# A change to a kernel

A Trainium2 kernel in raw Bass. Each change is traced through the code before it is run; then its result is given, and at the end why.

## The inputs

From the reference program:

~~~python
kernel_name = 'mk_flamingo_gated_d4_seqx_r8_dc3a0c'
~~~

The reference program's inputs, by name, type and shape:

~~~text
x: float32 [8, 128, 128]
ctx_1024: float32 [8, 128, 128]
_lenS2: int32 [8]
mask_BxSxS2_bf0: bool [8, 128, 128]
mask_BxSxS2_ik0: int32 [8, 128, 128]
g_xattn: float32 [4]
g_ffn: float32 [4]
L0_xattn_Wq: float32 [16, 64, 128]
L0_xattn_Wk: float32 [16, 64, 128]
L0_xattn_Wv: float32 [16, 64, 128]
L0_xattn_Wo: float32 [128, 1024]
L0_ffn_w_gate: float32 [512, 128]
L0_ffn_w_up: float32 [512, 128]
L0_ffn_w_down: float32 [128, 512]
L1_xattn_w_q: float32 [128, 128]
L1_xattn_w_k: float32 [128, 128]
L1_xattn_w_v: float32 [128, 128]
L1_xattn_w_o: float32 [128, 128]
L1_xattn_b_o: float32 [128]
L1_ffn_Wg: float32 [128, 8]
L1_ffn_W1: float32 [8, 128, 512]
L1_ffn_b1: float32 [8, 512]
L1_ffn_W2: float32 [8, 512, 128]
L1_ffn_b2: float32 [8, 128]
L2_xattn_W: float32 [128, 128]
L2_xattn_b: float32 [128]
L2_ffn_W_fc: float32 [512, 128]
L2_ffn_ln_w: float32 [512]
L2_ffn_ln_b: float32 [512]
L2_ffn_W_proj: float32 [128, 512]
L3_xattn_w_q: float32 [128, 128]
L3_xattn_b_q: float32 [128]
L3_xattn_w_k: float32 [128, 128]
L3_xattn_b_k: float32 [128]
L3_xattn_w_v: float32 [128, 128]
L3_xattn_b_v: float32 [128]
L3_xattn_w_o: float32 [128, 128]
L3_xattn_b_o: float32 [128]
L3_ffn_norm1_w: float32 [128]
L3_ffn_w1: float32 [512, 128]
L3_ffn_act_scale: float32 [1]
L3_ffn_act_bias: float32 [1]
L3_ffn_norm2_w: float32 [512]
L3_ffn_w2: float32 [128, 512]
~~~

## The kernel

This version passes the check below. Parts that the changes do not touch are left out, as marked.

~~~python
from contextlib import ExitStack
import concourse.bass as bass
from concourse import mybir
F32 = mybir.dt.float32
BF16 = mybir.dt.bfloat16
I32 = mybir.dt.int32
U8 = mybir.dt.uint8
U32 = mybir.dt.uint32
ALU = mybir.AluOpType
ACT = mybir.ActivationFunctionType
AX = mybir.AxisListType
P = 128
B = 8
N = B * P
H = 16
DK0 = 64
DK = P // H
GH = 4
G = H // GH
VW = DK + 1
VW0 = DK0 + 1
F = 512
FT = F // P
NE = 8
# ... lines 25 to 27 left out
SP_ = -(-CAP // SC)
SLOT = SC * SP_
REGION = N
NEG = -1e30
MAGIC = 1.5 * 2 ** 23
# ... lines 33 to 44 left out
TERNARY = ["gateT", "upT", "downT", "fcT", "projT", "w1T", "w2T"]
class Item:
    def __init__(self, b, rep):
        self.b, self.rep, self.k = b, rep, rep % 2
    def back(self, n):
        return Item(self.b - n, self.rep - n) if self.rep - n >= 0 else None
class Event:
    def __init__(self, sem, per, base):
        self.sem, self.per, self.base = sem, per, base
# ... lines 54 to 66 left out
def walk(eng, plan, stages, before={}, after={}, run=lambda layer, fn, it, *args: fn(it, *args)):
    def stage(layer, s, loop, lag, fn, *args):
        rep = s - lag
# ... lines 70 to 75 left out
    def slot(layer, s, entries, loop=None):
# ... lines 77 to 82 left out
    def single(layer, s, loop=None):
# ... lines 84 to 106 left out
EXPERT_BUFS = 5
A0, F0, A1, ROUTE, MOE, A2, F2, A3, F3 = range(9)
LAG = [3, 2, 3, 2, 3, 3, 3, 3, 3]
KIND = ["att", "ffn", "att", "route", "moe", "att_2", "ffn_2", "att", "ffn"]
SIDE = [0, 1, 0, 1, None, 2, 3, 0, 1]
# ... lines 112 to 114 left out
def build(nc, packs, rows_d, mask0_d, mask1_d, lens_d, experts_d, xrows_d, yrows_d, out_d):
    with ExitStack() as ctx:
        def sb(name, shape, dt=F32):
            return ctx.enter_context(nc.sbuf_tensor(name, shape, dt))
        def sem(name):
            return ctx.enter_context(nc.semaphore(name))
# ... lines 121 to 129 left out
        col = {}
        packed = []
        for n, pack in enumerate(PACKS):
# ... lines 133 to 135 left out
            for name, w in pack.items():
                col[name] = tile[:, at:at + w]
                at += w
        x_sb = col["x"].rearrange("p (b d) -> p b d", b=B)
        ctxT = col["ctxT"].rearrange("p (b t) -> p b t", b=B)
        ctx_tok = col["ctx"].rearrange("p (b d) -> p b d", b=B)
        ident = col["ident"]
        ones = col["ones"]
# ... lines 144 to 146 left out
        tanh_g = sb("tanh_g", [P, 8])
# ... lines 148 to 167 left out
        qz = sb("qz", [P, 2, F])
# ... lines 169 to 189 left out
        hid_f2, hT_f2 = qT[:, :, 0:F], qT[:, :, F:2 * F]
        prob = sb("prob", [P, 2, F])
        probT = sb("probT", [P, 2, F])
# ... lines 193 to 197 left out
        minus_magic = sb("minus_magic", [P, 1])[:, 0:1]
        xm = sb("xm", [P, 2, P])
        xqT = sb("xqT", [P, 2, P], BF16)
        qs = sb("qs", [P, 2, 8])
        hs = sb("hs", [P, 2, 8])
        hid = sb("hid", [P, 2, F])
        hid2 = sb("hid2", [P, 2, F])
        sg = sb("sg", [P, 2, F])
        hqT = sb("hqT", [P, 2, F], BF16)
        tern = {n: sb(f"t_{n}", [P, F], F32 if n in ("fcT", "projT") else BF16) for n in TERNARY}
        tmp_t = sb("tmp_t", [P, 2, F])
        asum = sb("asum", [P, len(TERNARY)])
        wmean = sb("wmean", [P, len(TERNARY)])
        winv = sb("winv", [P, len(TERNARY)])
        projw = sb("projw", [P, F])
# ... lines 213 to 226 left out
        k4 = {A1: moe_rows[:, :].rearrange("p (n f) -> p n f", f=F), A3: kz[:, :, :].rearrange("p k (n f) -> p (k n) f", f=F)}
        K4_BUFS = {A1: NE * SC * P // F, A3: B}
# ... lines 229 to 232 left out
        hT = kz[:, :, :].rearrange("p k (t n) -> p k t n", t=FT)[:, :, :, 0:SLOT]
        bank = [ctx.enter_context(nc.psum_tensor(f"bank{i}", [P, 512], F32)) for i in range(8)]
        S_BANK, T_BANK, O_BANK, R_BANK = (0, 1), (2, 3), (4, 5), (6, 7)
        KV_BANK = (T_BANK + O_BANK, S_BANK + T_BANK)
# ... lines 237 to 239 left out
        lens_loaded, kv_loaded = sem("lens_loaded"), sem("kv_loaded")
        ctx_loaded = [sem(f"ctx_loaded{n}") for n in range(2)]
        expert_loaded = [sem(f"expert_loaded{e}") for e in range(NE)]
        rows_clear, rows_zeroed = sem("rows_clear"), sem("rows_zeroed")
        scattered = sem("scattered")
        x_loaded = [sem(f"x_loaded{e}") for e in range(NE)]
        y_stored = [sem(f"y_stored{k}") for k in range(2)]
        y_fetched = [sem(f"y_fetched{b}") for b in range(B)]
        stored = sem("stored")
        pool_const = sem("pool_const")
        tern_dve = sem("tern_dve")
        kv_pe = sem("kv_pe")
# ... lines 252 to 257 stand in the diff
        fold_dve = sem("fold_dve")
        fold_pe = sem("fold_pe")
        crow_clear = sem("crow_clear")
        route_dve = sem("route_dve")
        route_act = sem("route_act")
        att = dict(ln=3, rs=2, xt=1, xt_sb=1, scores=G, shifted=2 * G, probs=G, probsT=G, probsT_sb=G, pv=G, y=1, resid=1)
        ffn = dict(ln=3, rs=2, xt=1, xt_sb=1, ht=1, ht_sb=1, y=1, resid=1)
        E = {
            A0: events(A0, **att, kps=2, k_sb=2, qps=2, q_sb=2, vps=2, v_sb=2, norm=2 * G, ot=2, ot_sb=2),
            F0: events(F0, **ffn, gate=1, up=1, tanh=1, gate_sb=1, up_sb=1, quant=5, hid=7),
            A1: events(A1, **att, q=1, q_sb=G, k4=1, norm=2, ot=1, ot_sb=1),
            ROUTE: events(ROUTE, ln=3, rs=2, xt=1, xt_sb=1, logits=1, lg=4, before=1, places=1, row=2),
            MOE: events(MOE, xt=1, xt_sb=1, h=FT, gelu=FT, y=1, yt_sb=1, yb=1, y_sb=2),
            A2: events(A2, sum=2, ln=3, rs=2, xt=1, xt_sb=1, scores=1, shift=2, probs=1, probsT=1, probsT_sb=1, pv=1,
                       norm=2, ot=1, ot_sb=1, y=1, resid=1),
            F2: events(F2, **ffn, up=1, gelu=1, hid=3, rs_hid=2),
            A3: events(A3, **att, q=1, q_sb=G, k4=1, norm=2, ot=1, ot_sb=1),
            F3: events(F3, **ffn, quant=8, rq=2, up=1, relu=1, squared=1, biased=1, sumsq=1, hw=1, rh=2, hq=7),
        }
        emptied = {
# ... lines 278 to 282 left out
            (F0, "xt"): ("xt_sb", 1), (F0, "gate"): ("gate_sb", 1), (F0, "up"): ("up_sb", 1), (F0, "ht"): ("ht_sb", 1),
            (F0, "y"): ("resid", 1),
            (F3, "xt"): ("xt_sb", 1), (F3, "up"): ("relu", 1), (F3, "ht"): ("ht_sb", 1), (F3, "y"): ("resid", 1),
            (F2, "xt"): ("xt_sb", 1), (F2, "up"): ("gelu", 1), (F2, "ht"): ("ht_sb", 1), (F2, "y"): ("resid", 1),
# ... lines 287 to 299 left out
        for t in range(FT):
            emptied[MOE, f"h{t}"] = ("gelu", t + 1)
        def wait(eng, layer, name, item, j=None):
            if item is not None:
                ev = E[layer][name]
                eng.wait_ge(ev.sem, ev.at(item, j))
        def bank_of_xt(layer):
            return S_BANK[0] if layer == A2 else R_BANK[0]
        def mine_of(layer):
            return slice(P, 2 * P) if layer == A2 else slice(0, P)
        bank_of_up = {F0: T_BANK[1], F2: T_BANK[1], F3: T_BANK[1]}
        bank_of_ht = {F0: T_BANK[1], F2: T_BANK[0], F3: T_BANK[0]}
# ... lines 312 to 314 left out
        def _(sp):
            end = sum(PACK_FIRST.values()) - 4 * P
            x_at, ctx_at = end - 2 * N, end - N
            def load_first(lo, hi, done):
                sp.dma_start(packed[0][:, lo:hi], packs[0][:, lo:hi]).then_inc(done, 16)
            load_first(0, x_at + 2 * P, loaded[0])
            load_first(ctx_at, ctx_at + 2 * P, ctx_loaded[0])
            def load_att0(n):
                part = slice(H * DK0 * n, H * DK0 * n + H * DK0)
                sp.dma_start(packed[1][:, part], packs[1][:, part]).then_inc(att0_loaded[n], 16)
# ... lines 325 to 370 left out
        def _(pool):
# ... lines 372 to 378 left out
            pool.tensor_copy(identb[:, :], ident).then_inc(pool_const, 1)
# ... lines 380 to 382 left out
            def masks():
                pool.wait_ge(loaded[2], 16)
                pool.tensor_copy(utrib[:, :], col["utri"]).then_inc(pool_const, 1)
                pool.wait_ge(mask1_loaded, 16)
                pool.tensor_scalar(neg1[:, :, :], mask1_i32[:, :, :], 0.0, NEG, ALU.is_equal, ALU.mult).then_inc(pool_const, 1)
# ... lines 388 to 390 left out
                pool.tensor_scalar(qneg[:, :], lens_f[:, :], col["piota"], NEG, ALU.is_le, ALU.mult).then_inc(pool_const, 1)
                pool.wait_ge(pool_const, 7)
                for b in range(B):
                    pool.tensor_scalar(neg2[:, b, :], col["kiota"], lens_f[:, b:b + 1], qneg[:, b:b + 1], ALU.is_ge,
                                       ALU.mult).then_inc(pool_const, 1)
            def inverse_root(it, layer, name, out, src, scale, eps):
                ev = E[layer][name]
                pool.tensor_scalar(out, src, scale, eps, ALU.mult, ALU.add).then_inc(ev.sem, 1)
                pool.wait_ge(ev.sem, ev.at(it, 1))
                pool.tensor_tensor(out, out, minus_half, ALU.pow).then_inc(ev.sem, 1)
            def rs(it, layer):
                wait(pool, layer, "ln", it, 2)
                inverse_root(it, layer, "rs", rstd[SIDE[layer]][:, it.k, 0:1], mv[SIDE[layer]][:, it.k, 1:2], 1.0, LN_EPS)
            def rs_hid(it):
# ... lines 405 to 413 stand in the diff
            def mask_keys(it, layer, kT):
                if it.rep == 0:
                    pool.wait_ge(kv_act, 2 if layer == A1 else 6)
                    if layer == A1:
                        pool.wait_ge(rows_zeroed, 48)
                    else:
                        wait(pool, MOE, "y", Item(NE - 1, NE - 1))
                n = K4_BUFS[layer]
                wait(pool, layer, "scores", it.back(n))
                pool.tensor_tensor(k4[layer][:, it.b % n, :].rearrange("p (h t) -> p h t", h=GH),
                                   kT[:, bass.ds(it.b, 1), :].to_broadcast([P, GH, P]),
                                   col["hmask"].rearrange("p (h a) -> p h a", a=1).to_broadcast([P, GH, P]),
                                   ALU.mult).then_inc(E[layer]["k4"].sem, 1)
# ... lines 427 to 446 left out
            stages = {
# ... lines 448 to 454 left out
                F3: [[None, None, None],
                     [(0, rs, F3), (0, rms, 'quant', 1, qs, P, 'rq'), None],
                     [None, None, None],
                     [(1, weigh), (1, rms, 'sumsq', 1, hs, F, 'rh'), None]],
# ... lines 459 to 461 left out
        def _(act):
            def evac(dst, src, layer, name, **kw):
                act.activation(dst, src, ACT.Identity if kw else ACT.Copy, **kw).then_inc(E[layer][name].sem, 1)
            def xt_sb(it, layer):
                wait(act, layer, "xt", it)
                evac(xnT[SIDE[layer]][:, it.k, :], bank[bank_of_xt(layer)][:, 0:P], layer, "xt_sb")
            def exps(it, layer, g):
                wait(act, layer, "shifted", it, 2 * g + 2)
                act.activation(prob[:, g % 2, :], prob[:, g % 2, :], ACT.Exp,
                               scale=float(DK0 if layer == A0 else DK) ** -0.5).then_inc(E[layer]["probs"].sem, 1)
            def probsT_sb(it, layer, g):
                wait(act, layer, "probsT", it, g + 1)
                evac(probT[:, g % 2, :], bank[T_BANK[g % 2]][:, :], layer, "probsT_sb")
            def k_sb(it, c):
                wait(act, A0, "kps", it, c + 1)
                evac(kz[:, it.k, 512 * c:512 * c + 512], bank[R_BANK[AT0[f"k{c}"]]][:, :], A0, "k_sb")
            def q_sb0(it, c):
                wait(act, A0, "qps", it, c + 1)
                evac(qT[:, it.k, 512 * c:512 * c + 512], bank[R_BANK[AT0[f"q{c}"]]][:, :], A0, "q_sb")
            def q_sb(it, layer):
                wait(act, layer, "q", it)
                for g in range(G):
                    mine = slice(GH * DK * g, GH * DK * g + GH * DK)
                    kw = dict(bias=col["bq_3"][mine]) if layer == A3 else {}
                    evac(qz[mine, it.k, P * g:P * g + P], bank[R_BANK[1]][mine, 0:P], layer, "q_sb", **kw)
            def ot_sb(it, layer):
                wait(act, layer, "ot", it)
                evac(oT[:, it.k, mine_of(layer)], bank[R_BANK[0]][:, 0:P], layer, "ot_sb")
            def exps2(it):
                wait(act, A2, "scores", it)
                wait(act, A2, "shift", it)
                act.activation(prob2[:, it.k, :], bank[S_BANK[1]][:, 0:P], ACT.Exp, bias=mx2[:, it.k, 1:2],
                               scale=float(P) ** -0.5, accum_out=rden2[:, it.k, 1:2]).then_inc(E[A2]["probs"].sem, 1)
            def probsT_sb2(it):
                wait(act, A2, "probsT", it)
                evac(probT2[:, it.k, :], bank[O_BANK[it.k]][:, 0:P], A2, "probsT_sb")
            def xq_sb(it, layer):
# ... lines 499 to 504 stand in the diff
                wait(act, F0, "gate", it)
                wait(act, F0, "quant", it)
                wait(act, F0, "hid", it.back(2))
                act.activation(sg[:, it.k, :], bank[T_BANK[0]][:, :], ACT.Tanh, scale=qs[:, it.k, 3:4]
                               ).then_inc(E[F0]["tanh"].sem, 1)
                evac(hid[:, it.k, :], bank[T_BANK[0]][:, :], F0, "gate_sb", scale=qs[:, it.k, 3:4])
            def up_sb(it):
                wait(act, F0, "up", it)
                wait(act, F0, "ht", it.back(2))
                evac(hid2[:, it.k, :], bank[bank_of_up[F0]][:, :], F0, "up_sb", scale=qs[:, it.k, 4:5])
            def relu3(it):
# ... lines 516 to 534 stand in the diff
                act.activation(hid_f2[:, it.k, :], bank[bank_of_up[F2]][:, :], ACT.Gelu).then_inc(E[F2]["gelu"].sem, 1)
            def hT_sb2(it):
                wait(act, F2, "ht", it)
                evac(hT_f2[:, it.k, :], bank[bank_of_ht[F2]][:, :], F2, "ht_sb")
            def gelu_e(it):
                wait(act, MOE, "y", it.back(2))
                for t in range(FT):
                    wait(act, MOE, "h", it, t + 1)
                    act.activation(hT[:, it.k, t, :], bank[t][:, 0:SLOT], ACT.Gelu_apprx_tanh,
                                   bias=expert[it.b % EXPERT_BUFS][:, F + t:F + t + 1]).then_inc(E[MOE]["gelu"].sem, 1)
            def yt_sb(it):
                if it.rep == 0:
                    act.wait_ge(loaded[4], 16)
                wait(act, MOE, "yb", it.back(2))
                wait(act, MOE, "y", it)
                evac(yT[:, it.k, :], bank[O_BANK[it.k]][:, 0:SLOT], MOE, "yt_sb", bias=col["b2T"][:, it.b:it.b + 1])
            def kv_sb(n, c):
                kT, va = ((kT_1, va_1), (kT_3, va_3))[n]
                kw = dict(bias=col["bk_3"]) if n else {}
                half = slice(4 * (c % 2), 4 * (c % 2) + 4)
                act.wait_ge(kv_pe, 4 * n + c + 1)
                if c < 2:
                    act.activation(kT[:, half, :].rearrange("p b t -> p (b t)"), bank[KV_BANK[n][c]][:, :],
                                   ACT.Identity if kw else ACT.Copy, **kw).then_inc(kv_act, 1)
# ... lines 559 to 564 left out
            def prepare():
                act.wait_ge(loaded[0], 16)
                act.activation(tanh_g[:, :], col["gates"], ACT.Tanh).then_inc(gates_ready, 1)
# ... lines 568 to 606 left out
        def _(pe):
# ... lines 608 to 611 left out
            def claim(it, layer, piece):
                found = before_in_bank(layer, piece, it.rep)
                if found is None:
                    return
                pl, pp, pb = found
                name, j = emptied[pl, pp]
                if pl != layer:
                    wait(pe, pl, name, Item(pb, pb), j)
                    if isinstance(it.b, int):
                        return
                    pl, pp, pb = before_in_bank(layer, piece, it.rep + 2)
                    pb -= 2
                    name, j = emptied[pl, pp]
                    assert pl == layer and E[layer][name].at(Item(pb, pb), j) > 0
                wait(pe, layer, name, Item(it.b + (pb - it.rep), pb), j)
            def bank_of(layer, piece, b):
# ... lines 628 to 630 left out
                if layer in (A0, A1, A3):
                    if piece[0] == "s":
                        return S_BANK[int(piece[1]) % 2]
# ... lines 634 to 638 left out
                if layer == A2:
                    return {"xt": S_BANK[0], "ot": 6, "y": 7, "s": S_BANK[1], "t": O_BANK[k], "pv": O_BANK[k]}[piece]
                if layer == ROUTE:
                    return {"xt": R_BANK[0], "lg": T_BANK[1], "places": R_BANK[0]}[piece]
                return {"xt": R_BANK[0], "gate": T_BANK[0], "up": bank_of_up[layer], "ht": bank_of_ht[layer],
                        "y": bank_of_y[layer]}[piece]
            def xt(it, layer):
                wait(pe, layer, "ln" if layer not in (F0, F3) else "quant", it)
                claim(it, layer, "xt")
                src = xn_all[:, it.b, :] if layer == ROUTE else (xm if layer in (F0, F3) else xn[SIDE[layer]])[:, it.k, :]
                pe.transpose(bank[bank_of_xt(layer)][:, 0:P], src, ident).then_inc(E[layer]["xt"].sem, 1)
            def row_scores0(it, c):
                for a in range(2):
                    claim(it, A0, f"s{2 * c + a}")
# ... lines 653 to 659 left out
                for t in range(4):
                    cols = slice(512 * c + P * t, 512 * c + P * t + P)
                    for a in range(2):
                        rows = slice(64 * a, 64 * a + 64)
                        mm_ = pe.matmul(bank[S_BANK[a]][:, P * t:P * t + P], qT[rows, it.k, cols], kz[rows, it.k, cols],
                                        start=False, stop=(t == 3))
                        if t == 3:
                            mm_.then_inc(E[A0]["scores"].sem, 1)
            def scores(it, layer, g):
                claim(it, layer, f"s{g}")
                out = bank[S_BANK[g % 2]]
# ... lines 671 to 678 left out
                mm_ = pe.matmul(out[:, :], qz[:, it.k, P * g:P * g + P], k4[layer][:, it.b % K4_BUFS[layer], :],
                                start=neg is None, stop=True)
                mm_.then_inc(E[layer]["scores"].sem, 1)
            def probsT(it, layer, g):
# ... lines 683 to 685 left out
                claim(it, layer, f"t{g}")
                for j in range(GH):
                    mm_ = pe.transpose(bank[T_BANK[g % 2]][:, P * j:P * j + P], prob[:, g % 2, P * j:P * j + P], ident)
                mm_.then_inc(E[layer]["probsT"].sem, 1)
            def pv(it, layer, g):
                wait(pe, layer, "probsT_sb", it, g + 1)
                if layer == A0:
# ... lines 693 to 695 left out
                    claim(it, layer, f"pv{g}")
                elif g == 0:
                    claim(it, layer, "pv0")
                for j in range(GH):
                    h = GH * g + j
                    if layer == A0:
                        h = 8 * (g // 2) + 2 * j + g % 2
                        mm_ = pe.matmul(bank[O_BANK[g % 2]][:, VW0 * j:VW0 * j + VW0], probT[:, g % 2, P * j:P * j + P],
                                        va0[:, it.k, h, :], start=True, stop=True)
                    else:
                        va = va_1 if layer == A1 else va_3
                        mm_ = pe.matmul(bank[O_BANK[it.k]][:, VW * h:VW * h + VW], probT[:, g % 2, P * j:P * j + P],
                                        va[:, bass.ds(it.b, 1), h, :], start=True, stop=True)
                mm_.then_inc(E[layer]["pv"].sem, 1)
            def proj0(it, which, c):
# ... lines 711 to 717 left out
                claim(it, A0, piece)
                out = bank[bank_of(A0, piece, it.rep)]
                if which == "v":
                    mm_ = pe.matmul(out[:, :], ctxT[:, it.b, :], col["wvT_0"][:, 512 * c:512 * c + 512], start=True, stop=True)
                else:
                    w = col["wkT_0" if which == "k" else "wqT_0"]
                    for t in range(4):
                        rhs = ctxT[:, bass.ds(it.b, 1), :] if which == "k" else xnT[0][:, it.k:it.k + 1, :]
                        mm_ = pe.matmul(out[:, P * t:P * t + P].rearrange("p (a n) -> p a n", a=1),
                                        w[:, 512 * c + P * t:512 * c + P * t + P], rhs, start=True, stop=True)
                mm_.then_inc(E[A0][which + "ps"].sem, 1)
            def ot0(it, c):
                wait(pe, A0, "norm", it, 4 * c + 4)
                piece = f"ot{c}"
                claim(it, A0, piece)
                out = bank[bank_of(A0, piece, it.rep)]
                for t in range(4):
                    mm_ = pe.transpose(out[:, P * t:P * t + P], o_n[:, it.k, 512 * c + P * t:512 * c + P * t + P], ident)
                mm_.then_inc(E[A0]["ot"].sem, 1)
            def y0(it):
# ... lines 738 to 740 left out
                claim(it, A0, "y")
                out = bank[R_BANK[1]][:, 0:P]
                for t in range(8):
                    mm_ = pe.matmul(out, oT[:, it.k, P * t:P * t + P], col["woT_0"][:, P * t:P * t + P],
                                    start=(t == 0), stop=(t == 7))
                mm_.then_inc(E[A0]["y"].sem, 1)
            def q(it, layer):
                wait(pe, layer, "xt_sb", it)
                claim(it, layer, "q")
                pe.matmul(bank[R_BANK[1]][:, 0:P], col["wqT_1" if layer == A1 else "wqT_3"], xnT[0][:, it.k, :],
                          start=True, stop=True).then_inc(E[layer]["q"].sem, 1)
            def ot(it, layer):
                wait(pe, layer, "norm", it)
                claim(it, layer, "ot")
                pe.transpose(bank[R_BANK[0]][:, 0:P], o_n[:, it.k, mine_of(layer)], ident).then_inc(E[layer]["ot"].sem, 1)
            def y(it, layer):
                n = {A1: 1, A2: 2, A3: 3}[layer]
                claim(it, layer, "y")
                out = bank[R_BANK[1]][:, 0:P]
                pe.matmul(out, ones, col[f"bo_{n}"], start=True, stop=False)
                wait(pe, layer, "ot_sb", it)
                pe.matmul(out, oT[:, it.k, mine_of(layer)], col[f"woT_{n}"], start=False, stop=True).then_inc(E[layer]["y"].sem, 1)
            def scores2(it):
                wait(pe, A2, "xt_sb", it)
                claim(it, A2, "s")
                if it.rep == 0:
                    pe.wait_ge(pool_const, 7 + B)
                out = bank[S_BANK[1]][:, 0:P].rearrange("p (a n) -> p a n", a=1)
                pe.matmul(out, identb[:, :], neg2[:, bass.ds(it.b, 1), :], start=True, stop=False)
                pe.matmul(out, xnT[SIDE[A2]][:, it.k, :], ctxT[:, bass.ds(it.b, 1), :], start=False, stop=True
                          ).then_inc(E[A2]["scores"].sem, 1)
            def probsT2(it):
                wait(pe, A2, "probs", it)
                claim(it, A2, "t")
                pe.transpose(bank[O_BANK[it.k]][:, 0:P], prob2[:, it.k, :], ident).then_inc(E[A2]["probsT"].sem, 1)
            def pv2(it):
                wait(pe, A2, "probsT_sb", it)
                claim(it, A2, "pv")
                pe.matmul(bank[O_BANK[it.k]][:, 0:P].rearrange("p (a n) -> p a n", a=1), probT2[:, it.k, :],
                          ctx_tok[:, bass.ds(it.b, 1), :], start=True, stop=True).then_inc(E[A2]["pv"].sem, 1)
            def up(it, layer, piece, w, lhs):
                wait(pe, layer, "xt_sb", it)
                claim(it, layer, piece)
                pe.matmul(bank[bank_of(layer, piece, it.rep)][:, :], lhs[:, it.k, :], w, start=True, stop=True
# ... lines 785 to 790 stand in the diff
                    wait(pe, layer, "hid", it)
                claim(it, layer, "ht")
                for t in range(FT):
                    mm_ = pe.transpose(bank[bank_of_ht[layer]][:, P * t:P * t + P], src[:, it.k, P * t:P * t + P], ident)
                mm_.then_inc(E[layer]["ht"].sem, 1)
            def y_ffn(it, layer, w):
                wait(pe, layer, "ht_sb", it)
                claim(it, layer, "y")
                out = bank[bank_of(layer, "y", it.rep)][:, 0:P]
                if layer == F2:
# ... lines 801 to 806 stand in the diff
            def logits(it):
                wait(pe, ROUTE, "xt_sb", it)
                claim(it, ROUTE, "lg")
                pe.matmul(bank[T_BANK[1]][:, 0:NE], xnT[1][:, it.k, :], col["wg"], start=True, stop=True
                          ).then_inc(E[ROUTE]["logits"].sem, 1)
            def xt_e(it):
                pe.wait_ge(x_loaded[it.b], 16)
                claim(it, MOE, "xt")
                for c in range(SC):
                    mm_ = pe.transpose(bank[R_BANK[0]][:, SP_ * c:SP_ * c + SP_], x_in[0:SP_, it.b, P * c:P * c + P],
                                       ident[0:SP_, 0:SP_])
                mm_.then_inc(E[MOE]["xt"].sem, 1)
            def hidden(it, piece):
                t = int(piece[1])
                claim(it, MOE, piece)
# ... lines 822 to 828 left out
            def down(it):
                claim(it, MOE, "y")
                w = expert[it.b % EXPERT_BUFS]
                for t in range(FT):
                    wait(pe, MOE, "gelu", it, t + 1)
                    mm_ = pe.matmul(bank[O_BANK[it.k]][:, 0:SLOT], w[:, F + FT + P * t:F + FT + P * t + P], hT[:, it.k, t, :],
                                    start=(t == 0), stop=(t == FT - 1))
                mm_.then_inc(E[MOE]["y"].sem, 1)
            def y_back(it):
                wait(pe, MOE, "yt_sb", it)
                claim(it, MOE, "yb")
                for c in range(SC):
                    mm_ = pe.transpose(bank[R_BANK[1]][0:SP_, P * c:P * c + P], yT[:, it.k, SP_ * c:SP_ * c + SP_], ident)
                mm_.then_inc(E[MOE]["yb"].sem, 1)
            def kv(n, c):
                first = 4 * (c % 2)
                out = bank[KV_BANK[n][c]]
                if c < 2:
                    mm_ = pe.matmul(out[:, :], col["wkT_3" if n else "wkT_1"],
                                    ctxT[:, first:first + 4, :].rearrange("p b t -> p (b t)"), start=True, stop=True)
                else:
# ... lines 850 to 852 left out
                    for b in range(4):
                        mm_ = pe.matmul(out[:, P * b:P * b + P], ctxT[:, first + b, :], col["wvT_13"][:, P * n:P * n + P],
                                        start=not n, stop=(not n or b == 3))
                mm_.then_inc(kv_pe, 1)
# ... lines 857 to 879 left out
            def places(it):
                claim(it, ROUTE, "places")
# ... lines 882 to 886 left out
            def fold():
                pe.wait_ge(tern_dve, 3 * len(TERNARY))
                wait(pe, MOE, "y_sb", Item(NE - 1, NE - 1))
                for t in range(FT):
                    mm_ = pe.matmul(bank[R_BANK[1]][0:1, 0:P], col["lnb_2"][:, t:t + 1], tern["projT"][:, P * t:P * t + P],
                                    start=(t == 0), stop=(t == FT - 1))
                mm_.then_inc(fold_pe, 1)
# ... lines 894 to 899 left out
            stages = {
# ... lines 901 to 904 left out
                F0: [[(2, y_ffn, F0, tern['downT']), (1, up, F0, 'up', tern['upT'][:, :], xqT)],
                     [],
                     [None, None, (0, xt, F0), (1, ht, F0)],
                     [(0, up, F0, 'gate', tern['gateT'][:, :], xqT), None]],
# ... lines 909 to 918 left out
                F2: [[None, (3, y_ffn, F2, projw)],
                     [None, None, (1, up, F2, 'up', tern['fcT'][:, :], xnT[SIDE[F2]])],
                     [None, None, None, (2, ht, F2)],
# ... lines 922 to 958 left out
            walk(pe, PLAN, stages,
                 before={(MOE, 0): kv3, (A0, 3): weight_sums, (F0, 0): ternary_ready(3), (A2, 0): fold,
                         (F2, 0): lambda: pe.wait_ge(fold_dve, FT + 1)})
        @block.vector
        def _(dve):
            def chain(layer, name, it, start=0):
                ev = E[layer][name]
                count = [start]
                def do(ins, hold=True):
                    ins.then_inc(ev.sem, 1)
                    count[0] += 1
                    yield
                    if hold:
                        dve.wait_ge(ev.sem, ev.at(it, count[0]))
# ... lines 973 to 989 left out
            def ln(it, layer):
                k = it.k
                wait(dve, layer, "rs", it)
                if it.rep >= 2:
                    wait(dve, layer, "xt", it.back(2))
# ... lines 995 to 1000 left out
                yield from do(dve.tensor_scalar(out, xs(it), mv[z][:, k, 0:1], rstd[z][:, k, 0:1], ALU.subtract, ALU.mult),
                   hold=layer in (F0, F3))
            def resid(it, layer):
# ... lines 1004 to 1008 left out
                dve.scalar_tensor_tensor(xs(it), out, tanh_g[:, n:n + 1], xs(it), ALU.mult, ALU.add
                                         ).then_inc(E[layer]["resid"].sem, 1)
            def resid_q(it, layer):
                wait(dve, layer, "y", it)
                scale = hs[:, it.k, 7:8]
                out = bank[bank_of_y[layer]][:, 0:P].rearrange("p (a n) -> p a n", a=1)
                dve.scalar_tensor_tensor(xs(it), out, scale, xs(it), ALU.mult, ALU.add).then_inc(E[layer]["resid"].sem, 1)
            def shifted(it, layer, g):
                src = bank[S_BANK[g % 2]][:, :].rearrange("p (h t) -> p h t", h=GH)
# ... lines 1018 to 1020 left out
                yield from do(dve.tensor_reduce(m, src, AX.X, ALU.max))
                if g >= 2 or it.rep >= 1:
                    wait(dve, layer, "probsT", it, g - 1)
                yield from do(dve.tensor_tensor(prob[:, g % 2, :].rearrange("p (h t) -> p h t", h=GH), src,
                                     m.rearrange("p (h a) -> p h a", a=1).to_broadcast([P, GH, P]), ALU.subtract),
                   hold=False)
            def v_sb(it, c):
# ... lines 1028 to 1030 left out
                wait(dve, A0, "pv", it.back(2), 2 * c + 2)
                dve.tensor_copy(va0[:, it.k, 8 * c:8 * c + 8, 0:DK0], bank[R_BANK[AT0[f"v{c}"]]][:, :].rearrange(
                    "p (h n) -> p h n", h=8)).then_inc(E[A0]["v_sb"].sem, 1)
            def ot_sb0(it, c):
                wait(dve, A0, "ot", it, c + 1)
                if c == 0:
                    wait(dve, A0, "y", it.back(2))
                dve.tensor_copy(oT[:, it.k, 512 * c:512 * c + 512], bank[R_BANK[AT0[f"ot{c}"]]][:, :]).then_inc(E[A0]["ot_sb"].sem, 1)
            def norm0(it, g):
                src = bank[O_BANK[g % 2]][:, 0:GH * VW0].rearrange("p (h n) -> p h n", h=GH)
# ... lines 1041 to 1043 left out
                yield from do(dve.reciprocal(r, src[:, :, DK0:VW0]))
                if g == 0:
                    wait(dve, A0, "ot", it.back(2))
                half = o_n[:, it.k, 512 * (g // 2):512 * (g // 2) + 512].rearrange("p (h a n) -> p h a n", h=GH, a=2)
                yield from do(dve.tensor_tensor(half[:, :, g % 2, :], src[:, :, 0:DK0], r.to_broadcast([P, GH, DK0]), ALU.mult), hold=False)
            def norm(it, layer):
                src = bank[O_BANK[it.k]][:, 0:H * VW].rearrange("p (h n) -> p h n", h=H)
# ... lines 1051 to 1053 left out
                yield from do(dve.reciprocal(r, src[:, :, DK:VW]))
                wait(dve, layer, "ot", it.back(2))
                yield from do(dve.tensor_tensor(o_n[:, it.k, 0:P].rearrange("p (h n) -> p h n", h=H), src[:, :, 0:DK],
                                     r.to_broadcast([P, H, DK]), ALU.mult), hold=False)
            def shift2(it):
                wait(dve, A2, "scores", it)
                wait(dve, A2, "probs", it.back(2))
                do = chain(A2, "shift", it)
                yield from do(dve.tensor_reduce(mx2[:, it.k, 0:1], bank[S_BANK[1]][:, 0:P], AX.X, ALU.max))
                yield from do(dve.tensor_scalar(mx2[:, it.k, 1:2], mx2[:, it.k, 0:1], -float(P) ** -0.5, None, ALU.mult), hold=False)
            def norm2(it):
# ... lines 1065 to 1067 left out
                yield from do(dve.reciprocal(rden2[:, it.k, 0:1], rden2[:, it.k, 1:2]))
                wait(dve, A2, "ot", it.back(2))
                yield from do(dve.tensor_scalar(o_n[:, it.k, P:2 * P], bank[O_BANK[it.k]][:, 0:P], rden2[:, it.k, 0:1], None, ALU.mult),
                   hold=False)
            def quant0(it):
# ... lines 1073 to 1076 left out
                wait(dve, F0, "up_sb", it.back(2))
                yield from do(dve.tensor_reduce(qs[:, k, 0:1], xn[1][:, k, :], AX.X, ALU.max, apply_absolute_value=True))
                yield from do(dve.tensor_scalar(qs[:, k, 1:2], qs[:, k, 0:1], 1e-5, 1.0 / 127.0, ALU.max, ALU.mult))
                yield from do(dve.reciprocal(qs[:, k, 2:3], qs[:, k, 1:2]))
                yield from do(dve.tensor_scalar(qs[:, k, 3:5], wmean[:, 0:2], qs[:, k, 1:2], None, ALU.mult))
                wait(dve, F0, "xt", it.back(2))
                yield from do(dve.tensor_scalar(xm[:, k, :], xn[1][:, k, :], qs[:, k, 2:3], MAGIC, ALU.mult, ALU.add))
            def hid0(it):
                k = it.k
                wait(dve, F0, "up_sb", it)
                do = chain(F0, "hid", it)
                yield from do(dve.scalar_tensor_tensor(hid[:, k, :], sg[:, k, :], 1.0, hid[:, k, :], ALU.add, ALU.mult))
                yield from do(dve.tensor_tensor(hid[:, k, :], hid[:, k, :], hid2[:, k, :], ALU.mult))
                yield from do(dve.tensor_reduce(hs[:, k, 0:1], hid[:, k, :], AX.X, ALU.max, apply_absolute_value=True))
                yield from do(dve.tensor_scalar(hs[:, k, 1:2], hs[:, k, 0:1], 1e-5, 1.0 / 127.0, ALU.max, ALU.mult))
                yield from do(dve.reciprocal(hs[:, k, 2:3], hs[:, k, 1:2]))
                yield from do(dve.tensor_scalar(hs[:, k, 7:8], hs[:, k, 1:2], wmean[:, 2:3], tanh_g[:, 4:5], ALU.mult, ALU.mult))
                yield from do(dve.tensor_scalar(hid2[:, k, :], hid[:, k, :], hs[:, k, 2:3], MAGIC, ALU.mult, ALU.add))
            def rms_quant(do, v, wm, xw):
                yield from do(dve.tensor_scalar(v[:, 5:6], v[:, 1:2], v[:, 4:5], 1e-5, ALU.mult, ALU.max))
                yield from do(dve.reciprocal(v[:, 6:7], v[:, 5:6]))
                yield from do(dve.tensor_scalar(v[:, 6:7], v[:, 6:7], v[:, 4:5], 127.0, ALU.mult, ALU.mult))
                yield from do(dve.tensor_scalar(v[:, 3:4], v[:, 5:6], wm, 1.0 / 127.0, ALU.mult, ALU.mult))
                yield from do(dve.tensor_scalar(xw, xw, v[:, 6:7], MAGIC, ALU.mult, ALU.add))
            def quant3(it):
                k = it.k
                do = chain(F3, "quant", it)
                wait(dve, F3, "xt", it.back(2))
                wait(dve, F3, "relu", it.back(2))
                yield from do(dve.tensor_tensor_reduce(xm[:, k, :], xn[1][:, k, :], xn[1][:, k, :], 1.0, 0.0, ALU.mult, ALU.add, qs[:, k, 0:1]))
                yield from do(dve.tensor_tensor(xm[:, k, :], xn[1][:, k, :], col["nw1"], ALU.mult))
                yield from do(dve.tensor_reduce(qs[:, k, 1:2], xm[:, k, :], AX.X, ALU.max, apply_absolute_value=True))
            def scale3(it):
                do = chain(F3, "quant", it, 3)
                k = it.k
                wait(dve, F3, "rq", it)
                yield from rms_quant(do, qs[:, k, :], wmean[:, 5:6], xm[:, k, :])
# ... lines 1114 to 1120 stand in the diff
                yield from do(dve.tensor_reduce(hs[:, k, 1:2], hid2[:, k, :], AX.X, ALU.max, apply_absolute_value=True))
                wait(dve, F3, "rh", it)
                yield from rms_quant(do, hs[:, k, :], wmean[:, 6:7], hid2[:, k, :])
                yield from do(dve.tensor_scalar(hs[:, k, 7:8], hs[:, k, 3:4], tanh_g[:, 7:8], None, ALU.mult))
            def hid2_stats(it):
                k = it.k
                wait(dve, F2, "gelu", it)
                do = chain(F2, "hid", it)
                yield from do(dve.bn_stats(stats_h[:, k, :], hid_f2[:, k, :]))
                yield from do(dve.bn_aggr(mv_h[:, k, :], stats_h[:, k, :]), hold=False)
            def hid2_ln(it):
                k = it.k
                do = chain(F2, "hid", it, 2)
                wait(dve, F2, "rs_hid", it)
                yield from do(dve.tensor_scalar(hid_f2[:, k, :], hid_f2[:, k, :], mv_h[:, k, 0:1], rstd[SIDE[F2]][:, k, 1:2], ALU.subtract, ALU.mult),
                   hold=False)
            def choose(it):
# ... lines 1138 to 1140 left out
                src = bank[T_BANK[1]][:, 0:NE]
                yield from do(dve.max(top[:, b, :], src))
                yield from do(dve.max_index(topi[:, b, :], top[:, b, :], src))
                eiota = col["eiota"].rearrange("p (k e) -> p k e", k=1).to_broadcast([P, TOPK, NE])
                yield from do(dve.tensor_tensor(oh[:, b, :, :], eiota, topi[:, b, 0:TOPK].rearrange("p (k a) -> p k a", a=1
                                                ).to_broadcast([P, TOPK, NE]), ALU.is_equal))
                yield from do(dve.tensor_tensor(chosen[:, b, :], oh[:, b, 0, :], oh[:, b, 1, :], ALU.add))
                if b == 0:
                    dve.tensor_scalar(before_b[:, 0, :], col["eiota"], float(REGION // P), None, ALU.mult
                                      ).then_inc(E[ROUTE]["before"].sem, 1)
                if b + 1 < B:
                    wait(dve, ROUTE, "before", it)
                    dve.tensor_tensor(before_b[:, b + 1, :], before_b[:, b, :], chosen[:, b, :], ALU.add
                                      ).then_inc(E[ROUTE]["before"].sem, 1)
            def row_numbers(it):
# ... lines 1156 to 1158 left out
                yield from do(dve.tensor_tensor(oh[:, it.b, :, :], oh[:, it.b, :, :], got, ALU.mult))
                yield from do(dve.tensor_reduce(row_of[:, it.b, :], oh[:, it.b, :, :], AX.X, ALU.max), hold=False)
            def weigh_experts():
                first = top[:, :, 0:1].to_broadcast([P, B, TOPK])
                rt.do(dve.tensor_tensor(w_tok[:, :, :], top[:, :, 0:TOPK], first, ALU.subtract), hold=False)
                for k in range(2):
                    rt.do(dve.memset(y_out[:, k, P * (SC - 1):P * SC], 0.0), hold=False)
            def share_experts():
                dve.wait_ge(route_act, 1)
                rt.do(dve.tensor_reduce(gsum[:, :], w_tok[:, :, :], AX.X, ALU.add))
                rt.do(dve.reciprocal(gsum[:, :], gsum[:, :]))
                rt.do(dve.tensor_tensor(w_tok[:, :, :], w_tok[:, :, :], gsum[:, :].rearrange("p (b k) -> p b k", k=1
                                        ).to_broadcast([P, B, TOPK]), ALU.mult))
                rt.do(dve.tensor_scalar(w_tok[:, :, :], w_tok[:, :, :], tanh_g[:, 5:6], None, ALU.mult))
            def xeT_sb(it):
                wait(dve, MOE, "xt", it)
                wait(dve, MOE, "h", it.back(2))
                dve.tensor_copy(xeT[:, it.k, :], bank[R_BANK[0]][:, 0:SLOT]).then_inc(E[MOE]["xt_sb"].sem, 1)
            def y_sb(it):
# ... lines 1178 to 1180 left out
                for rows, part in ((SP_, slice(0, P * (SC - 1))), (CAP - SP_ * (SC - 1), slice(P * (SC - 1), P * SC))):
                    dve.tensor_copy(y_out[0:rows, it.k, part], bank[R_BANK[1]][0:rows, part]).then_inc(E[MOE]["y_sb"].sem, 1)
            def moe_sum(it):
                dve.wait_ge(y_fetched[it.b], 16 * TOPK)
                do = chain(A2, "sum", it)
                for j in range(TOPK):
                    yield from do(dve.scalar_tensor_tensor(x_sb[:, it.b, :], y_got[:, it.b, j, :], w_tok[:, it.b, j:j + 1],
                                                           x_sb[:, it.b, :], ALU.mult, ALU.add))
# ... lines 1189 to 1191 left out
            class Count:
                def __init__(self, s):
                    self.s, self.n = s, 0
                def do(self, ins, hold=True):
                    ins.then_inc(self.s, 1)
                    self.n += 1
                    if hold:
                        dve.wait_ge(self.s, self.n)
            rt = Count(route_dve)
            sums, ternary = Count(wsum_dve), Count(tern_dve)
            def weights(it):
                for n in {1: range(0, 4), 2: range(4, 7)}.get(it.rep, ()):
                    dve.wait_ge(loaded[3], 16)
                    sums.do(dve.tensor_reduce(asum[:, n:n + 1], col[TERNARY[n]], AX.X, ALU.add, apply_absolute_value=True),
                            hold=False)
                    yield
                for n in {3: range(0, 3), 4: [3], 5: [4], 6: [5], 7: [6]}.get(it.rep, ()):
                    t = tmp_t[:, n % 2, :]
                    ternary.do(dve.tensor_scalar(t, col[TERNARY[n]], winv[:, n:n + 1], -1.0, ALU.mult, ALU.max), hold=False)
                    yield
                    dve.wait_ge(tern_dve, ternary.n)
                    ternary.do(dve.tensor_scalar(t, t, 1.0, MAGIC, ALU.min, ALU.add), hold=False)
                    yield
                    dve.wait_ge(tern_dve, ternary.n)
                    ternary.do(dve.tensor_scalar(tern[TERNARY[n]][:, :], t, MAGIC, None, ALU.subtract), hold=False)
                    yield
            def neg_mask(it):
                if it.rep == 0:
                    dve.wait_ge(mask0_loaded, 16)
                    dve.scalar_tensor_tensor(neg0[:, :, :], mask0_u8[:, :, :], NEG,
                                             col["causal"].rearrange("p (a t) -> p a t", a=1).to_broadcast([P, B, P]),
                                             ALU.mult, ALU.min).then_inc(prep_dve, 1)
            def means():
                dve.wait_ge(wsum_pe, 1)
                sums.do(dve.tensor_scalar(wmean[:, :], bank[R_BANK[0]][:, 0:len(TERNARY)], 1.0 / (P * F), None, ALU.mult))
                sums.do(dve.tensor_scalar(wmean[:, 0:3], wmean[:, 0:3], 1e-5, None, ALU.max), hold=False)
                sums.do(dve.tensor_scalar(wmean[:, 3:5], wmean[:, 3:5], 1e-6, None, ALU.add), hold=False)
                sums.do(dve.tensor_scalar(wmean[:, 5:7], wmean[:, 5:7], 1e-5, None, ALU.max))
                sums.do(dve.reciprocal(winv[:, :], wmean[:, :]))
                sums.do(dve.tensor_scalar(wmean[:, 0:1], wmean[:, 0:1], 0.5, None, ALU.mult))
                assert sums.n == RED_DONE
            def fold():
                fd = Count(fold_dve)
                dve.wait_ge(tern_dve, 3 * len(TERNARY))
                for t in range(FT):
# ... lines 1237 to 1241 left out
            def prepare():
                dve.memset(minus_magic, -MAGIC).then_inc(prep_dve, 1)
# ... lines 1244 to 1283 left out
def kernel(**inputs):
# ... lines 1285 to 1289 left out
    part = np.arange(P)
# ... lines 1291 to 1300 left out
    cols = dict(
# ... lines 1302 to 1304 left out
        ident=np.eye(P, dtype=f), ones=np.ones((P, P), f),
# ... lines 1306 to 1313 left out
        act_sb=everywhere(np.concatenate([a["L3_ffn_act_scale"], a["L3_ffn_act_bias"]])),
# ... lines 1315 to 1340 left out
~~~

## The check

Each version is built for the chip and then run in the instruction-level simulator with its race detector on. The run must end, and the outputs must be finite and agree with the reference within bounds. A version can fail by a data race, a semaphore race, a deadlock, NaN or inf, wrong values, a read of memory that it has not written, or a refusal by the build. The simulator fills memory that was never written with NaN and refuses most reads of bytes that still belong to an earlier tile.

## Change 1, to the kernel above

~~~diff
--- before.py
+++ after.py
@@ -252,6 +252,9 @@
         kv_act = sem("kv_act")
         prep_dve = sem("prep_dve")
         gates_ready = sem("gates_ready")
+        half_dve, half_pe = sem("half_dve"), sem("half_pe")
+        HALF = slice(0, F // 2), slice(F // 2, F)
+        HALF_SUM, HALF_QUANT, HALF_COPIED = 7, 12, 14
         cleared = sem("cleared")
         wsum_dve = sem("wsum_dve")
         wsum_pe = sem("wsum_pe")
@@ -405,9 +408,14 @@
                 wait(pool, F2, "hid", it, 2)
                 inverse_root(it, F2, "rs_hid", rstd[SIDE[F2]][:, it.k, 1:2], mv_h[:, it.k, 1:2], 1.0, LN_EPS)
             def rms(it, src, j, v, n, name):
-                wait(pool, F3, src, it, j)
+                if name == "rh" and it.rep == B - 1:
+                    pool.wait_ge(half_dve, HALF_SUM)
+                else:
+                    wait(pool, F3, src, it, j)
                 inverse_root(it, F3, name, v[:, it.k, 4:5], v[:, it.k, 0:1], 1.0 / n, 1e-8)
             def weigh(it):
+                if it.rep == B - 1:
+                    return
                 wait(pool, F3, "biased", it)
                 wait(pool, F3, "ht", it.back(2))
                 pool.tensor_tensor(hid2[:, it.k, :], hid[:, it.k, :], col["nw2"], ALU.mult).then_inc(E[F3]["hw"].sem, 1)
@@ -499,6 +507,10 @@
                 wait(act, layer, "xt", it)
                 evac(xqT[:, it.k, :], bank[R_BANK[0]][:, 0:P], layer, "xt_sb", bias=minus_magic)
             def hq_sb(it, layer):
+                if layer == F3 and it.rep == B - 1:
+                    act.wait_ge(half_pe, 1)
+                    evac(hqT[:, it.k, HALF[0]], bank[bank_of_ht[F3]][:, HALF[0]], F3, "ht_sb", bias=minus_magic)
+                    return
                 wait(act, layer, "ht", it)
                 evac(hqT[:, it.k, :], bank[bank_of_ht[layer]][:, :], layer, "ht_sb", bias=minus_magic)
             def half_gate(it):
@@ -516,19 +528,21 @@
                 k = it.k
                 wait(act, F3, "up", it)
                 wait(act, F3, "quant", it)
-                act.activation(sg[:, k, :], bank[bank_of_up[F3]][:, :], ACT.Relu, scale=qs[:, k, 3:4]
+                part = HALF[0] if it.rep == B - 1 else slice(0, F)
+                act.activation(sg[:, k, part], bank[bank_of_up[F3]][:, part], ACT.Relu, scale=qs[:, k, 3:4]
                                ).then_inc(E[F3]["relu"].sem, 1)
                 wait(act, F3, "relu", it)
-                act.activation(sg[:, k, :], sg[:, k, :], ACT.Square).then_inc(E[F3]["squared"].sem, 1)
+                act.activation(sg[:, k, part], sg[:, k, part], ACT.Square).then_inc(E[F3]["squared"].sem, 1)
             def hid3(it):
                 k = it.k
                 wait(act, F3, "hw", it.back(2))
                 wait(act, F3, "squared", it)
-                act.activation(hid[:, k, :], sg[:, k, :], ACT.Identity, bias=col["act_sb"][:, 1:2],
+                part = HALF[0] if it.rep == B - 1 else slice(0, F)
+                act.activation(hid[:, k, part], sg[:, k, part], ACT.Identity, bias=col["act_sb"][:, 1:2],
                                scale=col["act_sb"][:, 0:1]).then_inc(E[F3]["biased"].sem, 1)
                 wait(act, F3, "rh", it.back(2))
                 wait(act, F3, "biased", it)
-                act.activation(sg[:, k, :], hid[:, k, :], ACT.Square, accum_out=hs[:, k, 0:1]
+                act.activation(sg[:, k, part], hid[:, k, part], ACT.Square, accum_out=hs[:, k, 0:1]
                                ).then_inc(E[F3]["sumsq"].sem, 1)
             def gelu2(it):
                 wait(act, F2, "up", it)
@@ -785,6 +799,14 @@
                           ).then_inc(E[layer][piece].sem, 1)
             def ht(it, layer):
                 src = hid2 if layer != F2 else hid_f2
+                if layer == F3 and it.rep == B - 1:
+                    claim(it, F3, "ht")
+                    for n, out in enumerate((bank[bank_of_ht[F3]], bank[S_BANK[0]])):
+                        pe.wait_ge(half_dve, HALF_QUANT + n)
+                        for t in (2 * n, 2 * n + 1):
+                            mm_ = pe.transpose(out[:, P * t:P * t + P], hid2[:, it.k, P * t:P * t + P], ident)
+                        mm_.then_inc(half_pe, 1)
+                    return
                 if layer == F3:
                     wait(pe, layer, "hq", it)
                 else:
@@ -801,6 +823,8 @@
                     pe.matmul(out, ones, crow[:, :], start=True, stop=False)
                 src = hT_f2 if layer == F2 else hqT
                 for t in range(FT):
+                    if layer == F3 and it.rep == B - 1 and t == FT // 2:
+                        pe.wait_ge(half_dve, HALF_COPIED)
                     mm_ = pe.matmul(out, src[:, it.k, P * t:P * t + P], w[:, P * t:P * t + P],
                                     start=(t == 0 and layer != F2), stop=(t == FT - 1))
                 mm_.then_inc(E[layer]["y"].sem, 1)
@@ -1114,7 +1138,46 @@
             def ln_quant(it, layer):
                 yield from ln(it, layer)
                 yield from (quant0 if layer == F0 else quant3)(it)
+            def hq3_halves(it):
+                k, (lo, hi) = it.k, HALF
+                v, count = hs[:, k, :], [0]
+                def do(ins, hold=True):
+                    ins.then_inc(half_dve, 1)
+                    count[0] += 1
+                    yield
+                    if hold:
+                        dve.wait_ge(half_dve, count[0])
+                wait(dve, F3, "up", it)
+                yield from do(dve.tensor_scalar(sg[:, k, hi], bank[bank_of_up[F3]][:, hi], qs[:, k, 3:4], 0.0, ALU.mult, ALU.max))
+                yield from do(dve.tensor_tensor(sg[:, k, hi], sg[:, k, hi], sg[:, k, hi], ALU.mult))
+                yield from do(dve.tensor_scalar(hid[:, k, hi], sg[:, k, hi], col["act_sb"][:, 0:1], col["act_sb"][:, 1:2],
+                                                ALU.mult, ALU.add))
+                yield from do(dve.tensor_tensor_reduce(sg[:, k, hi], hid[:, k, hi], hid[:, k, hi], 1.0, 0.0, ALU.mult, ALU.add,
+                                                       v[:, 2:3]))
+                wait(dve, F3, "ht", it.back(2))
+                yield from do(dve.tensor_tensor(hid2[:, k, hi], hid[:, k, hi], col["nw2"][:, hi], ALU.mult))
+                wait(dve, F3, "biased", it)
+                yield from do(dve.tensor_tensor(hid2[:, k, lo], hid[:, k, lo], col["nw2"][:, lo], ALU.mult))
+                wait(dve, F3, "sumsq", it)
+                yield from do(dve.tensor_tensor(v[:, 0:1], v[:, 0:1], v[:, 2:3], ALU.add))
+                assert count[0] == HALF_SUM
+                yield from do(dve.tensor_reduce(v[:, 1:2], hid2[:, k, :], AX.X, ALU.max, apply_absolute_value=True))
+                wait(dve, F3, "rh", it)
+                yield from do(dve.tensor_scalar(v[:, 5:6], v[:, 1:2], v[:, 4:5], 1e-5, ALU.mult, ALU.max))
+                yield from do(dve.reciprocal(v[:, 6:7], v[:, 5:6]))
+                yield from do(dve.tensor_scalar(v[:, 6:7], v[:, 6:7], v[:, 4:5], 127.0, ALU.mult, ALU.mult))
+                yield from do(dve.tensor_scalar(hid2[:, k, lo], hid2[:, k, lo], v[:, 6:7], MAGIC, ALU.mult, ALU.add), hold=False)
+                assert count[0] == HALF_QUANT
+                yield from do(dve.tensor_scalar(hid2[:, k, hi], hid2[:, k, hi], v[:, 6:7], MAGIC, ALU.mult, ALU.add), hold=False)
+                dve.wait_ge(half_pe, 2)
+                yield from do(dve.tensor_scalar(hqT[:, k, hi], bank[S_BANK[0]][:, hi], -MAGIC, None, ALU.add), hold=False)
+                assert count[0] == HALF_COPIED
+                yield from do(dve.tensor_scalar(v[:, 3:4], v[:, 5:6], wmean[:, 6:7], 1.0 / 127.0, ALU.mult, ALU.mult))
+                yield from do(dve.tensor_scalar(v[:, 7:8], v[:, 3:4], tanh_g[:, 7:8], None, ALU.mult))
             def hq3(it):
+                if it.rep == B - 1:
+                    yield from hq3_halves(it)
+                    return
                 k = it.k
                 do = chain(F3, "hq", it)
                 wait(dve, F3, "hw", it)
~~~

### Trace

1. Hunks in order.
 - (a) New semaphores `half_dve` and `half_pe`, slices `HALF` = 0:256 and 256:512, constants 7, 12, 14.
 - (b) Pool: at rep 7 the `rh` root waits `half_dve >= 7`, and `weigh` returns, so `hw` is not incremented.
 - (c) ACT `hq_sb`: at rep 7, waits `half_pe >= 1` and copies only the low half of `T_BANK[0]` into `hqT`.
 - (d) ACT `relu3` and `hid3`: low half only at rep 7, on `sg`, `hid`, `T_BANK[1]` and `hs[:, k, 0:1]`.
 - (e) PE `ht`: four transposes, two into `T_BANK[0]` and two into `S_BANK[0]`, each pair incrementing `half_pe`.
 - (f) PE `y_ffn`: before t=2, waits `half_dve >= 14`.
 - (g) DVE: new `hq3_halves` replaces `hq3` at rep 7; k = 7 % 2 = 1.

2. Counts in `hq3_halves`, one per `do`: relu 1, square 2, affine 3, product-reduce 4, weighted high 5, weighted low 6, sum 7. `assert count[0] == HALF_SUM` holds. Then max 8, scale 9, reciprocal 10, scale 11, low quant 12, which matches `HALF_QUANT`. High quant is 13, the copy 14 (`HALF_COPIED`), then 15 and 16. Only DVE increments this semaphore, and its queue is strict FIFO, so each threshold has one meaning. PE waits 12 for n=0 and 13 for n=1, which are exactly the low and high quantized writes.

3. Does skipping `hw`, `hq` and `ht` at rep 7 strand a waiter? `hw` is waited by `hid3` with `it.back(2)`, so by a rep 9 that does not exist, and by the old `hq3` body, now bypassed. `hq` was waited in `ht`, whose new branch returns first. `ht` was waited by `hq_sb` (returns first) and by `it.back(2)` waits. `ht_sb`, `relu`, `squared`, `biased`, `sumsq`, `rh` and `y` still increment in full. F3 is the last layer, so a sharing of semaphores through `base` has no later user after it.

4. Scalar column `v[:, 0:1]`: ACT writes the low sum by `accum_out`, DVE waits `sumsq`, adds `v[:, 2:3]` in place, and Pool starts at `half_dve >= 7`. DVE next waits `rh` before reading `v[:, 4:5]`. `v[:, 2:3]` has its writer in op 4, held before op 7. Rep 5's Pool read of column 0 precedes ACT's new write through `wait(act, F3, "rh", it.back(2))`.

5. Overwriting on the same k=1 slots.
 - `sg` high: its last user was ACT's square at rep 5; DVE passed `rh` for rep 5, which Pool issues after `sumsq`.
 - `hid` high: its rep 5 reader on Pool ended before `hw`, which DVE waited in rep 5's `hq3`.
 - `hid2`: PE's rep 5 transposes are covered by `wait(dve, F3, "ht", it.back(2))`, placed before the first write.
 - `hid` low is read after `wait(dve, F3, "biased", it)`. While ACT squares it, DVE only reads it.
 - `hqT` high follows `half_pe >= 2`, from PE instructions which should stand behind rep 5's `y_ffn`, two items older; the F3 row of PE stages is left out. PE matmuls complete in program order.

6. DVE is a new reader of `col["nw2"]` and `col["act_sb"]`. Are they loaded for it? Pool used `nw2` before rep 5's `hw`, and ACT used `act_sb` before rep 5's `biased`. DVE waited on semaphores downstream of both, so the loads are ordered before it.

7. `S_BANK[0]` is written without a `claim`. Its latest occupants before that are A3's even scores; A3's final one for item 7 is g=2. The chain runs `shifted`, `probs`, `probsT`, `pv`, `norm`, `y`, `resid`, then F3's own norm, up and hq for item 7. PE waits `half_dve >= 13`, downstream of all of this, so both DVE reads of those scores are done. A later A3 item does not exist. The bank is written by 2 × 128 columns at 256:512, and DVE reads exactly `hi` after `half_pe >= 2`.

8. `T_BANK[0]` is still claimed for `ht`. ACT may read its low half while PE writes `S_BANK[0]`; those are different banks. Only columns 0:256 are transposed there and only those are copied.

9. `T_BANK[1]`: ACT reads `bank[bank_of_up[F3]][:, part]` after `up` and `quant`; DVE reads columns 256:512 after `up`. Nothing orders these two reads. The Trainium skill's PSUM page states that any two engines on one bank and quadrant in the same cycle collide on silicon, reads against reads and disjoint columns included. So on the chip this is a hazard. As data, though, both only read, and the bytes are disjoint. Whether the simulator's detector counts a read pair is not shown; a memory-race detector needs a write among the two. This stays open as the main risk.

10. Can the mid-body `dve.wait_ge(half_pe, 2)` block for ever? PE must reach `ht` of rep 7. Its claim needs `ht_sb` of the previous item, from ACT. PE work ahead of it is `y_ffn` of older items, whose claims need older `resid` events on DVE. Those items lag two or more behind and should stand earlier on DVE's queue, but the F3 stage rows are left out, so their exact slots cannot be verified. ACT's `hid3` for rep 7 uses only `up`, `quant` and rep 5 events. Pool's `rh` needs count 7, issued well ahead of the wait. No printed line closes a cycle.

11. Operands. The DVE copy reads one fp32 PSUM input and writes bf16 SBUF. `tensor_scalar` with two fp32 `[P, 1]` scalars is legal, both from `act_sb`. The product-reduce follows `quant3`'s argument order. Subtracting `MAGIC` after the PE transpose equals ACT's `minus_magic` bias.

12. Values: low ReLU, square and affine on ACT, and the same on DVE for the high half; the sum of squares is over 512 by addition; the max is over all of `hid2`. `y_ffn` reads t=0,1 after `ht_sb` and t=2,3 after 14. `hs[:, k, 7:8]` is written and held ahead of `resid_q`, on the same engine. The arithmetic agrees.

13. Could rep 7 fall inside a dynamic loop, where the literal test would select differently per engine? The plan is left out; `weights` already keys on literal reps up to 7, consistent with singles there.

14. Weighing: no certain fault appears. The riskiest access is the unordered ACT/DVE read pair on `T_BANK[1]`, followed by the DVE wait on PE. For the new writes in `S_BANK[0]`, `pe.wait_ge(half_dve, HALF_QUANT + n)` closes them. The forecast is a pass, with a bank conflict as the leading alternative.

Verdict before the run: it passes the check (chance of passing: 70 in 100).

### Result

The version failed with a data race.

~~~text
PsumBankConflict: PSUM bank conflict (core 0): DVE READ(bank3) and the earlier Activation READ(bank3) both use PSUM bank 3, partitions 0-31, and nothing orders them: the earlier instruction is Activation instruction #525 and engine DVE is only synchronized with Activation instructions through #524.
Prior Instruction I-1714 : ACT Activation wait:S[ffn_quant]>=104 out=[dt.float32@sg_set+512:[[1024, 128], [1, 256]]] in=[dt.float32@bank3_set:[[512, 128], [1, 256]], 0, dt.float32@qs_set+11:[[16, 128], [1, 1]], 0] func=ActivationFunctionType.Relu  update:S[ffn_relu]++1
Current Instruction I-7219 : DVE TensorScalarPtr wait:S[ffn_up]>=16 out=[dt.float32@sg_set+768:[[1024, 128], [1, 256]]] in=[dt.float32@bank3_set+256:[[512, 128], [1, 256]], dt.float32@qs_set+11:[[16, 128], [1, 1]], 0] op0=AluOpType.mult reverse0=False op1=AluOpType.max reverse1=False apply_transpose=False is_tensor_scalar_addr=False is_scalar_tensor_tensor=False is_tensor_tensor_scan=False negate_second_output=False  update:S[half_dve]++1
~~~

## Trying a fix

Step 9 found it: ACT I-1714 (ACT #525, update `ffn_relu`) and DVE I-7219 (wait `ffn_up` >= 16) both read bank 3, `T_BANK[1]`, partitions 0-31. DVE knows ACT only through #524. Waiting for rep 7's `relu` supplies the missing order; no other printed access repeats the slip.

~~~diff
--- before.py
+++ after.py
@@ -1149,4 +1149,5 @@
                         dve.wait_ge(half_dve, count[0])
                 wait(dve, F3, "up", it)
+                wait(dve, F3, "relu", it)
                 yield from do(dve.tensor_scalar(sg[:, k, hi], bank[bank_of_up[F3]][:, hi], qs[:, k, 3:4], 0.0, ALU.mult, ALU.max))
                 yield from do(dve.tensor_tensor(sg[:, k, hi], sg[:, k, hi], sg[:, k, hi], ALU.mult))
~~~

ACT's bank read completes before `relu` increments, and its later rep 7 square, affine and sum touch only SBUF, so DVE then reads bank 3 alone. The old `hq3` first waited `hw`, which already lay behind `relu`, so the earlier wait should close no cycle. No count changes. The remaining risk is a hidden fault in the unclaimed `S_BANK[0]`, or in left-out stage rows. Chance of passing: 85 in 100.

The patched version passed the check.

The pass confirms that rep 7's `relu` wait orders the two reads and that no other fault shows in the check; the patched version was not run on a chip. The patch cures the fault with the one wait the shared bank needs. It gives up the overlap of DVE's first instruction with ACT's Relu; the remaining split of the work stays. The feared faults in `S_BANK[0]` and the left-out stage rows did not appear.

## Why change 1 failed

The rule that decides the case is in the message, and the Trainium skill's PSUM page agrees: two engines must not use one bank and quadrant at once, reads against reads and disjoint columns included. The page reports wrong data and error 1004 for such overlaps, so on a chip the values read could be wrong whenever the two reads overlap.

Before the change, only ACT's `relu3` read F3's `up` result, so that result had no second reader.

The trace in hindsight. The forecast was wrong at step 9. That step kept the pair as the main risk but discounted it with "a memory-race detector needs a write among the two", a rule that nothing printed supports.

The PSUM rule is about bank and quadrant, not bytes, and the check counts a bank conflict among data races. One bank, the same quadrants, two engines and nothing that orders their accesses were therefore enough to forecast a failure. Step 14 made the pair the leading alternative but still forecast a pass.

The table entry `(F3, "up"): ("relu", 1)` named ACT's Relu as the event that empties F3's `up` result, so a DVE reader of that result was new. The patched version makes that reader wait for the same event.

The recounts hold: the sum is 7, the low quantization 12 and the copy 14. Steps 7 and 8 rightly separate the transposes' banks 0 and 2.

To carry over. When a change gives a PSUM bank a user on a second engine, look for something that orders the two engines' accesses, or for different banks or different quadrants. Disjoint columns and read-only access do not make one bank and quadrant safe.
